# A change to a kernel

A Trainium2 kernel in raw Bass. Each change is traced through the code before it is run; then its result is given, and at the end why.

## The inputs

From the reference program:

~~~python
kernel_name = 'mk_perceiver_d2_seqx_r8_b15bf7'
~~~

The reference program's inputs, by name, type and shape:

~~~text
x: float32 [1, 64, 128]
ctx_1024: float32 [1, 6272, 128]
L0_xattn_Wq: float32 [128, 128]
L0_xattn_bq: float32 [128]
L0_xattn_Wk: float32 [128, 128]
L0_xattn_bk: float32 [128]
L0_xattn_Wv: float32 [128, 128]
L0_xattn_bv: float32 [128]
L0_xattn_Wo: float32 [128, 128]
L0_xattn_bo: float32 [128]
L0_attn_Wq: float32 [16, 64, 128]
L0_attn_bq: float32 [16, 64]
L0_attn_Wk: float32 [16, 64, 128]
L0_attn_bk: float32 [16, 64]
L0_attn_Wv: float32 [16, 64, 128]
L0_attn_bv: float32 [16, 64]
L0_attn_proj: float32 [1024, 128]
L0_ffn_router_w: float32 [128, 8]
L0_ffn_w1: float32 [8, 128, 128]
L0_ffn_w2: float32 [8, 128, 128]
L0_ffn_shared_gate_up: float32 [128, 256]
L0_ffn_shared_down: float32 [128, 128]
L0_ffn_shared_gate_w: float32 [128, 1]
L1_xattn_Wq: float32 [128, 128]
L1_xattn_bq: float32 [128]
L1_xattn_Wk: float32 [128, 128]
L1_xattn_bk: float32 [128]
L1_xattn_Wv: float32 [128, 128]
L1_xattn_bv: float32 [128]
L1_xattn_Wp: float32 [128, 128]
L1_xattn_bp: float32 [128]
L1_xattn_q_gamma: float32 [8]
L1_xattn_q_beta: float32 [8]
L1_xattn_k_gamma: float32 [8]
L1_xattn_k_beta: float32 [8]
L1_attn_qkv_w: float32 [384, 128]
L1_attn_qkv_b: float32 [384]
L1_attn_proj_w: float32 [128, 128]
L1_attn_proj_b: float32 [128]
L1_ffn_gate_w: float32 [128, 32]
L1_ffn_shared_gate_w: float32 [128, 256]
L1_ffn_shared_up_w: float32 [128, 256]
L1_ffn_shared_down_w: float32 [256, 128]
L1_ffn_routed_gate_w: float32 [32, 128, 256]
L1_ffn_routed_up_w: float32 [32, 128, 256]
L1_ffn_routed_down_w: float32 [32, 256, 128]
~~~

## The kernel

This version passes the check below. Parts that the changes do not touch are left out, as marked.

~~~python
from contextlib import ExitStack
import numpy as np
import concourse.bass as bass
from concourse import mybir
F32 = mybir.dt.float32
F32R = mybir.dt.float32r
U32 = mybir.dt.uint32
# ... lines 8 to 13 stand in the diff
S = 6272
H = 16
DH = D // H
NG = 4
HG = H // NG
GC = HG * DH
GQ = HG * T
# ... lines 21 to 23 left out
CW = BT * P
AUG = DH + 1
SH = 16
SD = 64
NP_ = SH // 2
E0, E1 = 8, 32
F0, F1 = 128, 256
# ... lines 31 to 36 stand in the diff
KC = [(0, 2), (2, 4), (4, 7), (7, 10), (10, NB)]
CTX_PIECES = [0, 512, 1536, 3072, 4608, S]
MAXN = 2 * NB
KEYS_AHEAD = 6
STEPS_OF_GROUP = [[0]] + [[b, b + 1] for b in range(1, NB, 2)]
MAX_BANKS = (4, 5, 7)
PROBS = 3
# ... lines 44 to 76 left out
    at = c + KEYS_AHEAD
    return range(done[at - 1] if at else 0, done[at] if c + 1 < NB else NB)
def v_bank(l, c):
    return 2 + c % 2 if l == 0 else c % 4
def width(c):
    return min(CW, S - c * CW)
def tiles(i):
# ... lines 84 to 99 stand in the diff
    return sum(w for _, _, w in PACKS[pack])
NEAR = (3 * S - words("tail1")) // EW
assert (E1 - NEAR) * EW <= words("first") + words("early") + words("late")
def perceiver(nc, ctxT, packs, experts, out):
    with ExitStack() as ctx:
        def sb(name, shape, dt=F32):
            return ctx.enter_context(nc.sbuf_tensor(name, shape, dt))
        def sem(name):
            return ctx.enter_context(nc.semaphore(name))
        ps = ctx.enter_context(nc.psum_tensor("ps", [P, 8, 512], F32))
        arena = sb("arena", [P, 3 * S])
        ctx_sb, khi, klo = arena[:, 0:S], arena[:, S:2 * S], arena[:, 2 * S:3 * S]
        kst = sb("kst", [P, 2, S], F32R)
        qst = sb("qst", [P, NG, GQ], F32R)
        vaug = sb("vaug", [P, NT, H, AUG])
        prob = sb("prob", [P, PROBS, BT * GQ])
        w0 = sb("w0", [P, words("first") + words("early") + words("late")])
# ... lines 117 to 123 stand in the diff
        y = sb("y", [T, D])
        yT2 = sb("yT2", [P, 2 * T])
        attT = sb("attT", [P, T])
        avsb = sb("avsb", [P, GQ])
        eps_col = sb("eps_col", [P, 1])
        mx = sb("mx", [P, 2, NB])
        mneg = sb("mneg", [P, 2])
        mhl = sb("mhl", [P, 2, 2])
        st6 = sb("st6", [T, 6])
        mv = sb("mv", [T, 2])
        lnv = sb("lnv", [T, 1])
        rstd = sb("rstd", [T, 1])
        stat = sb("stat", [P, 4 * 16])
        idx8 = sb("idx8", [P, 8], U32)
        view = {}
        late_at = words("first") + words("early")
        base = {"first": (w0, 0), "early": (w0, words("first")), "late": (w0, late_at), "const": (consts, 0), "rows": (rows, 0),
                "small1": (small1, 0), "raw1": (w0, late_at),
                "tail1": (arena, NEAR * EW)}
        for pack, items in PACKS.items():
            t, at = base[pack]
            for name, r, w in items:
                view[name] = t[0:r, at:at + w]
# ... lines 147 to 156 stand in the diff
        s1_qk, s1_r = scratch[0:T, 0:2 * D], scratch[0:T, 2 * D:6 * D]
        s1_v = sa_k[0:T, 0:H * AUG].rearrange("p (h a) -> p h a", a=AUG)
        SL = (E0 + 2) // 2
        f0_sig, f0_h, f0_hT = (flat[:, k * SL * F0:(k + 1) * SL * F0] for k in range(3))
        vflat = vaug.rearrange("p t h a -> p (t h a)")
        f1_mask, f1_x, f1_h1 = (vflat[:, k * E1 * T:(k + 1) * E1 * T].rearrange("p (e q) -> p e q", e=E1) for k in range(3))
        f1_he = (f1_x, f1_h1)
        f1_u, f1_sig, f1_h = (flat[0:T, k * 2 * F1:(k + 1) * 2 * F1].rearrange("p (w f) -> p w f", w=2) for k in range(3))
        f1_hT, y2, f1_row = flat[:, 1536:1792], flat[:, 1792:1920], flat[:, 1920:1984]
        def expert(e):
            return arena[:, e * EW:(e + 1) * EW] if e < NEAR else w0[:, (e - NEAR) * EW:(e - NEAR + 1) * EW]
        in_pack = {n: sem("in_" + n) for n in PACKS}
# ... lines 169 to 173 left out
        ones_set = sem("ones_set")
# ... lines 175 to 183 left out
        q_ready = sem("q_ready")
# ... lines 185 to 199 left out
        ln_ps = sem("ln_ps")
        ln_yT = sem("ln_yT")
        once = {}
        def nth(tag):
            return int(tag[2:]) + 1
        def ev(name):
            if name not in once:
# ... lines 207 to 212 stand in the diff
            a, b = b0 * CW, min(b1 * CW, S)
            queue.wait_ge(k_split, l * NB + min(b1, NB))
            queue.wait_ge(ones_set, G % 2 + 1)
            if G >= 2:
                queue.wait_ge(scores_done, NB * (G - 2) + b1)
            for r, src in ((0, khi), (LO_Q, khi), (LO_K, klo)):
                to = HR * p + r
                queue.dma_start(kst[to:to + HC, G % 2, a:b].bitcast(F32),
                                src[g * GC + HC * p:g * GC + HC * (p + 1), a:b]).then_inc(in_stack[G % 2][k][p], 16)
        @block.sync
        def _(sp):
            def load(pack):
                t, at = base[pack]
                rmax = max(r for _, r, _ in PACKS[pack])
                sp.dma_start(t[0:rmax, at:at + words(pack)], packs[pack][0:rmax, :]).then_inc(in_pack[pack], 16)
            def stack(l, g, k):
                stack_half(sp, l, g, k, 0)
            def load_experts(i, e0, e1):
                t, at = (arena, e0 * EW) if e0 < NEAR else (w0, (e0 - NEAR) * EW)
# ... lines 232 to 236 left out
            for i in range(len(in_ctx)):
                ctx_piece(i)
                if i == 0:
                    load("early")
            ahead = 2
            for k in range(len(KC) + ahead):
                if k < len(KC):
                    stack(0, 0, k)
                if k >= ahead:
                    stack(0, 1, k - ahead)
            load("raw1")
            load("rows")
            load("small1")
            for g in (2, 3):
                for k in range(len(KC)):
                    stack(0, g, k)
            sp.wait_ge(ev("l1_weights"), 1)
            load("late")
            for g in range(2):
                for k in range(len(KC)):
                    stack(1, g, k)
# ... lines 258 to 263 left out
            for g in (2, 3):
                for k in range(len(KC)):
                    stack(1, g, k)
# ... lines 267 to 269 left out
                        sp.wait_ge(in_stack[s][k][p], 48 * 4)
            load("tail1")
            load_experts(2, first, NEAR)
            sp.wait_ge(ev("out_ready"), 1)
            sp.dma_start(out, x).then_inc(out_stored, 16)
            sp.wait_ge(out_stored, 16)
        @block.gpsimd
# ... lines 277 to 285 stand in the diff
            for k in range(len(KC) + ahead):
                if k < len(KC):
# ... lines 288 to 293 stand in the diff
            pool.wait_ge(av_done, NG * NB)
            nc.gpsimd.memset(flat[:, 0:1024], 0.0).then_inc(ev("qbd_zero"), 1)
            pool.wait_ge(ev("qbd_zero"), 1)
            for c in range(NB):
                a, b = c * CW, c * CW + width(c)
                pool.wait_ge(k_rstd, c + 1)
                nc.gpsimd.tensor_tensor(klo[:, a:b], klo[:, a:b], khi[:, a:b], ALU.mult).then_inc(k_scaled, 1)
                for k, (_, b1) in enumerate(KC):
                    if c == min(b1 + 2, NB - 1):
                        stack(1, 0, k)
            for g in range(1, NG):
                for k in range(len(KC)):
                    stack(1, g, k)
        @block.scalar
        def _(act):
            n = [0]
            def link(ins):
                n[0] += 1
                ins.then_inc(act_step, 1)
                act.wait_ge(act_step, n[0])
            act.dma_start(consts[:, :], packs["const"]).then_inc(in_pack["const"], 16)
            nc.scalar.preload_act_table_set("natural_log_exp_and_others")
            def v_out(l, c):
                k = tiles(c)
                act.wait_ge(v_proj, l * NB + c + 1)
                nc.scalar.activation(vaug[:, BT * c:BT * c + k, :, 0:DH],
                                     ps[:, v_bank(l, c), 0:k * D].rearrange("p (t h d) -> p t h d", t=k, h=H),
# ... lines 321 to 327 left out
            def keys_until(n):
                for step in range(key_step[0], n):
                    c = step // 2
                    if step % 2 == 0 and c < NB:
                        a, b = c * CW, c * CW + width(c)
                        act.wait_ge(k_proj, NB + c + 1)
                        nc.scalar.activation(klo[:, a:b], ps[:, c % 2, 0:width(c)], ACT.Identity, bias=bk1g[:, 0:1],
                                             scale=view["kgb"][:, 0:1])
# ... lines 336 to 362 left out
            act.wait_ge(in_pack["first"], 16)
# ... lines 364 to 369 left out
            act.wait_ge(ev("l1_weights"), 1)
# ... lines 371 to 399 left out
            act.wait_ge(ev("q1_var"), 1)
            link(nc.scalar.activation(q_b, ps[:, 6, 256:256 + NG * T], ACT.Ln, bias=eps_col[:, 0:1]))
            nc.scalar.activation(q_b, q_b, ACT.Exp, scale=-0.5).then_inc(ev("q1_std"), 1)
# ... lines 403 to 407 left out
            nc.scalar.activation(sa_s[:], sa_s[:], ACT.Exp, scale=DH ** -0.5).then_inc(ev("sa1_exp"), 1)
# ... lines 409 to 420 left out
        def _(dve):
            n = [0]
            def link(ins):
                n[0] += 1
                ins.then_inc(dve_step, 1)
                dve.wait_ge(dve_step, n[0])
            V = nc.vector
            def norm(tag, copies=1):
                link(V.bn_stats(st6[:, :], x))
                V.bn_aggr(mv[:, :], st6[:, :]).then_inc(ln_var, 1)
                dve.wait_ge(ln_var, nth(tag))
                dve.wait_ge(ln_std, nth(tag))
                V.tensor_scalar(y[:, :], x, mv[:, 0:1], rstd[:, 0:1], ALU.subtract, ALU.mult).then_inc(ln_y, 1)
# ... lines 434 to 445 stand in the diff
                bnk = MAX_BANKS[s % 3]
                dve.wait_ge(max_made, slots_before(l) + s + 1)
                if kind == "shift":
                    for p in range(2):
                        r = HR * p + SHIFT
                        last = V.tensor_copy(qst[r:r + 2, g, p * P:(p + 1) * P], ps[r:r + 2, bnk, p * P:(p + 1) * P])
                    last.then_inc(shift_ready, 1)
# ... lines 453 to 463 left out
            def shift(reads):
                dve.wait_ge(max_read, reads)
                link(V.tensor_reduce(mneg[:, :], mx[:, :, :], AX, ALU.max))
                link(V.tensor_scalar(mneg[:, :], mneg[:, :], -1.0, None, ALU.mult))
# ... lines 468 to 475 left out
            def keys_until(n):
                for c in range(key_step[0], min(n, NB)):
                    a, b = c * CW, c * CW + width(c)
                    dve.wait_ge(k_scaled, c + 1)
                    V.tensor_scalar(khi[:, a:b].bitcast(F32R), klo[:, a:b], view["kgb"][:, 1:2], None,
                                    ALU.add).then_inc(k_full, 1)
                    dve.wait_ge(k_full, NB + c + 1)
                    V.scalar_tensor_tensor(klo[:, a:b], klo[:, a:b], view["kgb"][:, 1:2], khi[:, a:b],
                                           ALU.add, ALU.subtract).then_inc(k_split, 1)
                    key_step[0] = c + 1
            def split(c):
                a, b = c * CW, c * CW + width(c)
                dve.wait_ge(k_full, c + 1)
                V.scalar_tensor_tensor(klo[:, a:b], ps[:, c % 2, 0:width(c)], view["bk0"], khi[:, a:b],
                                       ALU.add, ALU.subtract).then_inc(k_split, 1)
            def cross(l):
# ... lines 492 to 499 left out
                for n, slots in enumerate(STEP_SLOTS):
# ... lines 501 to 503 left out
                    if j == 0 and g >= 1:
                        copy_acc(G0 + g - 1)
                    if l == 0 and g == NG - 1 and j == 1:
                        dve.wait_ge(ev("l1_wkps"), 1)
                        V.tensor_copy(wk1c[:, :], ps[:, 7, 0:D])
                        V.tensor_copy(bk1c[:, :], ps[:, 7, D:D + 1])
# ... lines 510 to 516 stand in the diff
                o = ps[0:T, 6, GQ:GQ + H * AUG].rearrange("p (h a) -> p h a", a=AUG)
                link(V.reciprocal(stat[0:T, 0:H], o[:, :, DH]))
                att = y[:, :].rearrange("p (h a) -> p h a", a=DH)
                link(V.tensor_tensor(att, o[:, :, 0:DH], stat[0:T, 0:H].unsqueeze(2).to_broadcast([T, H, DH]), ALU.mult))
                V.tensor_tensor(y[:, :], y[:, :], bv, ALU.add).then_inc(ev(f"{tag}_att"), 1)
                link(V.tensor_tensor(x, x, bo, ALU.add))
                dve.wait_ge(ev(f"{tag}_attps"), 1)
                V.tensor_copy(attT[:, :], ps[:, 6, 0:T]).then_inc(ev(f"{tag}_attT"), 1)
                dve.wait_ge(ev(f"{tag}_proj"), 1)
                link(V.tensor_tensor(x, ps[0:T, 6, 128:256], x, ALU.add))
            def shifted_scores(tag):
# ... lines 528 to 530 left out
                link(V.tensor_reduce(stat[:, 0:8], scores3, AX, ALU.max))
                V.tensor_tensor(s3, scores3, stat[:, 0:8].unsqueeze(2).to_broadcast([P, 8, T]),
                                ALU.subtract).then_inc(ev(f"{tag}_shifted"), 1)
            def turned(tag, half):
                dve.wait_ge(ev(f"{tag}_pT"), half + 1)
                V.tensor_copy(sa_pT[0:T, half * 512:(half + 1) * 512], ps[0:T, 4 + half, :]).then_inc(ev(f"{tag}_pTs"), 1)
            V.memset(eps_col[:, :], EPS).then_inc(ev("eps_set"), 1)
# ... lines 538 to 551 stand in the diff
            dve.wait_ge(in_pack["rows"], 16)
            cross_out(0, view["bv0"], view["bo0"], "x0")
            norm("ln1")
            dve.wait_ge(ev("qbd_zero"), 1)
            dve.wait_ge(ev("sa0_q"), 1)
            q3 = sa_q[:].rearrange("p (j c) -> p j c", j=NP_)
            for hh in range(2):
                r = slice(64 * hh, 64 * hh + 64)
                V.tensor_tensor(q3[r, :, r], ps[r, 4, :].rearrange("p (j q) -> p j q", q=T),
                                view["bqa"][r].unsqueeze(2).to_broadcast([64, NP_, T]), ALU.add)
            V.tensor_tensor(sa_k[:].rearrange("p (j q) -> p j q", q=T), ps[:, 5, :].rearrange("p (j q) -> p j q", q=T),
                            view["bka"].unsqueeze(2).to_broadcast([P, NP_, T]), ALU.add).then_inc(ev("sa0_qk"), 1)
# ... lines 564 to 567 left out
            link(V.tensor_reduce(stat[:, 8:16], s3, AX, ALU.add))
            link(V.reciprocal(stat[:, 8:16], stat[:, 8:16]))
            V.tensor_tensor(s3, s3, stat[:, 8:16].unsqueeze(2).to_broadcast([P, 8, T]),
                            ALU.mult).then_inc(ev("sa0_probs"), 1)
# ... lines 572 to 575 left out
            V.tensor_tensor(sa_k[:].rearrange("p (h q) -> p h q", h=SH), ps[:, 6, :].rearrange("p (h q) -> p h q", h=SH),
                            view["bva"].unsqueeze(2).to_broadcast([P, SH, T // 2]), ALU.add).then_inc(ev("sa0_zT"), 1)
            dve.wait_ge(ev("sa0_proj"), 1)
            link(V.scalar_tensor_tensor(x, ps[0:T, 7, 0:D], SD ** -0.5, x, ALU.mult, ALU.add))
# ... lines 580 to 584 left out
            V.tensor_scalar(stat[:, 8:9], stat[:, 24:25], -1.0, None, ALU.mult).then_inc(ev("ffn0_negmax"), 1)
# ... lines 586 to 588 left out
            link(V.scalar_tensor_tensor(stat[:, 40:48], view["iota"][:, 0:E0], stat[:, 33:34], stat[:, 40:48],
                                        ALU.is_equal, ALU.add))
            dve.wait_ge(ev("ffn0_exp"), 1)
            link(V.reciprocal(stat[:, 9:10], stat[:, 9:10]))
            link(V.tensor_scalar(stat[:, 9:10], stat[:, 9:10], 0.5, None, ALU.mult))
            wt = stat[:, 56:56 + SL]
            V.scalar_tensor_tensor(wt[0:T, :], stat[0:T, 0:SL], stat[0:T, 9:10], stat[0:T, 40:40 + SL],
                                   ALU.mult, ALU.mult)
            V.scalar_tensor_tensor(wt[T:P, 0:E0 - SL], stat[T:P, SL:E0], stat[T:P, 9:10], stat[T:P, 40 + SL:48],
                                   ALU.mult, ALU.mult)
            link(V.tensor_scalar(wt[T:P, SL - 2:SL - 1], stat[T:P, 10:11], 0.25, 0.25, ALU.mult, ALU.add))
            dve.wait_ge(ev("ffn0_sig"), 1)
            for k in range(SL):
                r = slice(0, P if k < SL - 1 else T)
                sl = f0_sig[r, k * F0:(k + 1) * F0]
                last = V.tensor_scalar(sl, sl, wt[r, k:k + 1], wt[r, k:k + 1], ALU.mult, ALU.add)
# ... lines 605 to 607 left out
            V.tensor_tensor(f0_h[0:T, up], hid[0:T, up], f0_sig[0:T, up], ALU.mult)
            link(V.tensor_tensor(f0_h[:, 0:(SL - 1) * F0], hid[:, 0:(SL - 1) * F0], f0_sig[:, 0:(SL - 1) * F0], ALU.mult))
            shared = slice((SL - 2) * F0, (SL - 1) * F0)
            V.tensor_tensor(f0_h[T:P, shared], hid[T:P, up], f0_h[T:P, shared], ALU.mult).then_inc(ev("ffn0_h"), 1)
# ... lines 612 to 617 left out
            link(V.tensor_tensor(x, ps[0:T, 4, 0:D], x, ALU.add))
            norm("ln3")
            dve.wait_ge(ev("q1_ps"), 1)
            qa3 = q_a.rearrange("p (g q) -> p g q", g=NG)
            link(V.tensor_tensor(qa3, ps[:, 6, 0:NG * T].rearrange("p (g q) -> p g q", g=NG),
                                 bq1c[:, :].unsqueeze(2).to_broadcast([P, NG, T]), ALU.add))
            V.tensor_tensor(q_b, q_a, q_a, ALU.mult).then_inc(ev("q1_sq"), 1)
            keys_until(NB)
            dve.wait_ge(ev("q1_std"), 1)
# ... lines 627 to 633 stand in the diff
            dve.wait_ge(ev("sa1_qkps"), 1)
            link(V.tensor_tensor(s1_qk, ps[0:T, 4, 0:2 * D], view["bqkv1"][:, 0:2 * D], ALU.add))
            qk = s1_qk.rearrange("p (h a) -> p h a", a=DH)
            r1 = s1_r[:, 0:2 * D].rearrange("p (h a) -> p h a", a=DH)
            r2 = s1_r[:, 2 * D:4 * D].rearrange("p (h a) -> p h a", a=DH)
            half = DH // 2
            V.tensor_tensor(r1, qk, view["cos"].unsqueeze(1).to_broadcast([T, 2 * H, DH]), ALU.mult)
            V.tensor_tensor(r2[:, :, 0:half], qk[:, :, half:DH],
                            view["sin"][:, 0:half].unsqueeze(1).to_broadcast([T, 2 * H, half]), ALU.mult)
            link(V.tensor_tensor(r2[:, :, half:DH], qk[:, :, 0:half],
                                 view["sin"][:, half:DH].unsqueeze(1).to_broadcast([T, 2 * H, half]), ALU.mult))
            V.tensor_tensor(s1_r[:, 0:2 * D], s1_r[:, 0:2 * D], s1_r[:, 2 * D:4 * D], ALU.add).then_inc(ev("sa1_rope"), 1)
            link(V.tensor_tensor(x, x, view["bproj1"], ALU.add))
            dve.wait_ge(ev("sa1_qkT"), 1)
            V.tensor_copy(attT[:, :], ps[:, 7, 0:T])
            for hh in range(2):
                V.tensor_tensor(sa_q[:, hh * 512:(hh + 1) * 512].rearrange("p (h k) -> p h k", k=T),
                                ps[:, 7, T:2 * T].unsqueeze(1).to_broadcast([P, H // 2, T]),
                                view["headmask"][:, hh * H // 2:(hh + 1) * H // 2].unsqueeze(2).to_broadcast([P, H // 2, T]),
                                ALU.mult).then_inc(ev("sa1_qk"), 1)
            V.memset(s1_v[:, :, DH], 1.0)
            dve.wait_ge(ev("sa1_vps"), 1)
            V.tensor_tensor(s1_v[:, :, 0:DH], ps[0:T, 5, 0:D].rearrange("p (h a) -> p h a", a=DH),
                            view["bqkv1"][:, 2 * D:3 * D].rearrange("p (h a) -> p h a", a=DH),
                            ALU.add).then_inc(ev("sa1_vs"), 1)
# ... lines 659 to 661 left out
            o = ps[:, 7, 0:H // 2 * AUG].rearrange("p (j a) -> p j a", a=AUG)
            link(V.reciprocal(stat[:, 0:8], o[:, :, DH]))
            y4 = y[:, :].rearrange("p (j u a) -> p j u a", u=2, a=DH)
            for u in range(2):
                r = slice(64 * u, 64 * u + 64)
                last = V.tensor_tensor(y4[:, :, u, :], o[r, :, 0:DH], stat[r, 0:8].unsqueeze(2).to_broadcast([T, 8, DH]), ALU.mult)
# ... lines 668 to 671 left out
            link(V.tensor_tensor(x, ps[0:T, 6, 128:256], x, ALU.add))
# ... lines 673 to 682 left out
            for e in range(E1):
                V.scalar_tensor_tensor(f1_x[:, e, :], f1_row, view["iota"][:, e:e + 1], yT[:, :],
                                       ALU.is_equal, ALU.mult).then_inc(ev("ffn1_x"), 1)
            dve.wait_ge(ev("top1_tanh"), 1)
            link(V.tensor_scalar(stat[0:T, 10:11], stat[0:T, 8:9], 0.5, 0.5, ALU.mult, ALU.add))
            V.tensor_scalar(stat[0:T, 11:12], stat[0:T, 10:11], 0.5, None, ALU.mult).then_inc(ev("top1_score"), 1)
            link(V.tensor_tensor(stat[0:T, 12:13], stat[0:T, 10:11], stat[0:T, 10:11], ALU.mult))
            dve.wait_ge(ev("shared_tanh"), 1)
            V.tensor_copy(f1_u[:, 1, :], ps[T:P, 5, 0:F1])
            link(V.tensor_scalar(f1_sig[:, 1, :], f1_sig[:, 1, :], 0.5, 0.5, ALU.mult, ALU.add))
            link(V.tensor_tensor(f1_h[:, 1, :], ps[0:T, 5, 0:F1], f1_sig[:, 1, :], ALU.mult))
            V.tensor_tensor(f1_h[:, 1, :], f1_h[:, 1, :], f1_u[:, 1, :], ALU.mult).then_inc(ev("shared_h"), 1)
            EC = 8
            for c in range(E1 // EC):
                es = slice(c * EC, (c + 1) * EC)
                V.tensor_tensor(f1_mask[:, es, :], f1_row.unsqueeze(1).to_broadcast([P, EC, T]),
                                view["iota"][:, es].unsqueeze(2).to_broadcast([P, EC, T]), ALU.is_equal)
# ... lines 700 to 702 left out
            link(V.tensor_scalar(f1_sig[:, 0, :], f1_sig[:, 0, :], 0.5, 0.5, ALU.mult, ALU.add))
            link(V.scalar_tensor_tensor(f1_h[:, 0, :], ps[0:T, 4, 0:F1], stat[0:T, 12:13], f1_sig[:, 0, :],
                                        ALU.mult, ALU.mult))
            V.tensor_tensor(f1_h[:, 0, :], f1_h[:, 0, :], f1_u[:, 0, :], ALU.mult).then_inc(ev("ffn1_h"), 1)
# ... lines 707 to 710 left out
            for a, b in HE_CHUNKS:
                for k in range(2):
                    last = V.tensor_tensor(f1_he[k][:, a:b, :], f1_mask[:, a:b, :],
                                           f1_hT[:, k * T:(k + 1) * T].unsqueeze(1).to_broadcast([P, b - a, T]), ALU.mult)
# ... lines 715 to 718 left out
            V.tensor_tensor(x, ps[0:T, 4, 0:D], x, ALU.add).then_inc(ev("out_ready"), 1)
        @block.tensor
        def _(pe):
            mm = nc.tensor.matmul
            def one(out_, lhsT, rhs, start=True, stop=True):
                return mm(out_, lhsT, rhs, start=start, stop=stop, skip_group_check=True)
# ... lines 725 to 733 left out
            def keep_busy(n):
                for _ in range(n):
                    one(ps[:, 0, 0:2 * P], ident, view["sel"][:, 0:1].to_broadcast([P, 2 * P]))
            def yT_of(tag):
                pe.wait_ge(ln_y, nth(tag))
                nc.tensor.transpose(ps[:, 7, 0:T], y[:, :], ident[0:T, 0:T]).then_inc(ln_ps, 1)
                pe.wait_ge(ln_yT, nth(tag))
            def key_chunk(l, c, w):
# ... lines 742 to 748 left out
                one(ps[:, c % 2, 0:width(c)], w, ctx_sb[:, a:b]).then_inc(k_proj, 1)
            def var_chunk(c):
# ... lines 751 to 754 left out
                one(ps[:, 2 + c % 2, 0:width(c)], view["avg"], khi[:, a:b]).then_inc(k_var, 1)
            def v_chunk(l, c, w):
# ... lines 757 to 759 left out
                for t in range(tiles(c)):
                    a = (BT * c + t) * P
                    last = one(ps[:, v_bank(l, c), t * D:(t + 1) * D], ctx_sb[:, a:a + P], w)
# ... lines 763 to 768 left out
            def max_scores(G, k, p, bnk):
                a, b = k * CW, k * CW + width(k)
                r = slice(HR * p, HR * (p + 1))
                return one(ps[:, bnk, 0:width(k)], qst[r, G % NG, p * P:(p + 1) * P], kst[r, G % 2, a:b])
            def max_slot(l, s):
# ... lines 774 to 780 left out
                if kind == "shift":
                    for p in range(2):
                        r = HR * p + SHIFT
                        last = one(ps[r:r + 2, bnk, p * P:(p + 1) * P], mhl[:, p, :], ident)
# ... lines 785 to 794 left out
            def scores(G, i):
# ... lines 796 to 801 left out
                for t in range(tiles(i)):
                    a = (BT * i + t) * P
                    last = one(dst[:, t * GQ:(t + 1) * GQ], kst[:, G % 2, a:a + P], qst[:, G % NG, :])
                last.then_inc(scores_done, 1)
            def weighted(G, i):
# ... lines 807 to 811 left out
                for p in range(2):
                    for t in range(tiles(i)):
                        h = HG * g + 2 * p
                        last = one(ps[32 * t:32 * t + 2 * AUG, 6, p * P:(p + 1) * P],
# ... lines 816 to 819 left out
            def gather(G):
                g = G % NG
                pe.wait_ge(acc_copied, G + 1)
                for h in range(HG):
                    c = GQ + (HG * g + h) * AUG
                    last = one(ps[0:T, 6, c:c + AUG], avsb[:, h * T:(h + 1) * T],
                               view["sel"][:, (h % 2) * AUG:(h % 2 + 1) * AUG], start=False)
                last.then_inc(o_ready, 1)
            def cross(l):
# ... lines 829 to 832 left out
                for n, slots in enumerate(STEP_SLOTS):
# ... lines 834 to 843 left out
                        weighted(G, i)
                    for s in left:
                        max_slot(l, s)
                    if j == 1 and g >= 1:
                        gather(G0 + g - 1)
                    if l == 0 and g == NG - 1 and j == 1:
                        pe.wait_ge(in_pack["raw1"], 16)
# ... lines 851 to 858 stand in the diff
                gather(G0 + NG - 1)
            def cross_out(w, tag):
                pe.wait_ge(ev(f"{tag}_att"), 1)
                nc.tensor.transpose(ps[:, 6, 0:T], y[:, :], ident[0:T, 0:T]).then_inc(ev(f"{tag}_attps"), 1)
                pe.wait_ge(ev(f"{tag}_attT"), 1)
                one(ps[0:T, 6, 128:256], attT[:, :], w).then_inc(ev(f"{tag}_proj"), 1)
            def causal_mask():
                one(ps[:, 6, :], ident, view["causal"].unsqueeze(1).to_broadcast([P, 8, T]), stop=False)
            def turn_probs(tag, ready, steps=0, busy=0):
                pe.wait_ge(ev(ready), 1)
                for j in range(8):
                    last = nc.tensor.transpose(ps[0:T, 4 + j // 4, (j % 4) * P:(j % 4 + 1) * P], sa_s[:, j * T:(j + 1) * T], ident)
                    if j % 4 == 3:
                        last.then_inc(ev(f"{tag}_pT"), 1)
                keys_until(steps)
                keep_busy(busy)
                pe.wait_ge(ev(f"{tag}_pTs"), 2)
            pe.wait_ge(in_pack["first"], 16)
            key_chunk(0, 0, view["wk0"])
            pe.wait_ge(in_pack["const"], 16)
# ... lines 879 to 886 stand in the diff
                    key_chunk(0, c + KEYS_AHEAD, view["wk0"])
                if c == 0:
                    pe.wait_ge(q_ready, 1)
                if c >= 0:
                    max_pair(0, c)
                for v in v_schedule(c):
                    v_chunk(0, v, view["wv0"])
            pe.wait_ge(v_set, NB)
            pe.wait_ge(v_ones, 1)
            pe.wait_ge(ones_set, 2)
            cross(0)
            keys_until(DONE["out"])
            cross_out(view["wo0"], "x0")
            keys_until(DONE["ln1"])
            yT_of("ln1")
            pe.wait_ge(in_pack["late"], 16)
            for w, bnk in (("wqa", 4), ("wka", 5)):
                for h in range(SH):
                    last = one(ps[64 * (h % 2):64 * (h % 2) + 64, bnk, (h // 2) * T:(h // 2 + 1) * T],
                               view[w][:, h * SD:(h + 1) * SD], yT[:, :])
# ... lines 907 to 910 left out
            for j in range(NP_):
                last = one(ps[:, 6, j * T:(j + 1) * T], sa_q[:, j * P:(j + 1) * P], sa_k[:, j * T:(j + 1) * T],
                           start=False)
            last.then_inc(ev("sa0_scores"), 1)
            for k in range(2):
                last = one(ps[0:T, 4 + k, :], yT[:, :], view["wva"][:, k * 512:(k + 1) * 512])
# ... lines 917 to 920 left out
            for h in range(SH):
                for u in range(2):
                    q0 = (h // 2) * P + (h % 2) * T
                    last = one(ps[64 * u:64 * u + 64, 6, h * (T // 2):(h + 1) * (T // 2)],
# ... lines 925 to 929 left out
            for r in range(NP_):
                last = one(ps[0:T, 7, 0:D], zT[:, r, :], view["proja"][:, r * D:(r + 1) * D],
# ... lines 932 to 935 left out
            one(ps[:, 6, 0:E0 + 1], yT2[:, :], view["router0"]).then_inc(ev("ffn0_logits"), 1)
            hid = ps[:, 4:6, :].rearrange("p a b -> p (a b)")
            for a, b in ((0, 512), (512, SL * F0)):
                for hh in range(2):
                    last = one(hid[64 * hh:64 * hh + 64, a:b], yT[:, :], view["w1"][:, hh * SL * F0 + a:hh * SL * F0 + b])
# ... lines 941 to 943 left out
            nc.tensor.transpose(ps[:, 6, 64:64 + T], f0_h[0:T, (SL - 1) * F0:SL * F0], ident[0:T, 0:T])
            for k in range(SL - 1):
                last = nc.tensor.transpose(ps[:, 7, k * P:(k + 1) * P], f0_h[:, k * F0:(k + 1) * F0], ident)
# ... lines 947 to 949 left out
            for e in range(E0 + 1):
                hh, k = e // SL, e % SL
                last = one(ps[0:T, 4, 0:D], f0_hT[:, k * P + hh * T:k * P + hh * T + T],
                           view["w2"][:, e * D:(e + 1) * D] if e < E0 else view["sdown0"], start=(e == 0), stop=(e == E0))
            last.then_inc(ev("ffn0_y"), 1)
            keys_until(STEPS)
            pe.wait_ge(in_pack["small1"], 16)
            pe.wait_ge(k_sq, NB)
            v_chunk(1, 0, view["wv1"])
# ... lines 959 to 970 stand in the diff
                max_pair(NG, c)
                for v in range(4 + (NB - 4) * c // NB, 4 + (NB - 4) * (c + 1) // NB):
                    v_chunk(1, v, view["wv1"])
            pe.wait_ge(v_set, 2 * NB)
            cross(1)
            keep_busy(2)
            cross_out(view["wp1"], "x1")
            keep_busy(4)
            yT_of("ln4")
            pe.wait_ge(in_pack["tail1"], 16)
            one(ps[0:T, 4, 0:2 * D], yT[:, :], view["wqkv1"][:, 0:2 * D]).then_inc(ev("sa1_qkps"), 1)
            one(ps[0:T, 5, 0:D], yT[:, :], view["wqkv1"][:, 2 * D:3 * D]).then_inc(ev("sa1_vps"), 1)
# ... lines 983 to 985 left out
            for k in range(2):
                last = nc.tensor.transpose(ps[:, 7, k * T:(k + 1) * T], s1_r[:, k * D:(k + 1) * D], ident[0:T, 0:T])
            last.then_inc(ev("sa1_qkT"), 1)
            keep_busy(2)
            for hh in range(2):
                pe.wait_ge(ev("sa1_qk"), hh + 1)
                last = one(ps[64 * hh:64 * hh + 64, 6, :], attT[:, :], sa_q[:, hh * 512:(hh + 1) * 512], start=False)
# ... lines 993 to 996 left out
            for h in range(H):
                hh, j = h // 8, h % 8
                u = 64 * (h % 2)
                last = one(ps[u:u + 64, 7, (h // 2) * AUG:(h // 2 + 1) * AUG], sa_pT[0:T, j * P + hh * T:j * P + hh * T + T],
# ... lines 1001 to 1004 left out
            nc.tensor.transpose(ps[:, 6, 0:T], y[:, :], ident[0:T, 0:T]).then_inc(ev("sa1_oT"), 1)
            pe.wait_ge(ev("sa1_oTs"), 1)
            one(ps[0:T, 6, 128:256], attT[:, :], view["wproj1"]).then_inc(ev("sa1_proj"), 1)
            keep_busy(3)
            yT_of("ln5")
            one(ps[0:T, 6, 0:E1], yT[:, :], view["gate1"]).then_inc(ev("ffn1_logits"), 1)
            keep_busy(2)
            pe.wait_ge(ev("top1_index"), 1)
            one(ps[:, 7, 0:T], stat[0:T, 9:10].to_broadcast([T, P]), ident[0:T, 0:T]).then_inc(ev("index_row"), 1)
            for hh in range(2):
                last = one(ps[64 * hh:64 * hh + 64, 5, 0:F1], yT[:, :], view["sgu1"][:, hh * F1:(hh + 1) * F1])
# ... lines 1016 to 1018 left out
            for e in range(E1):
                pe.wait_ge(ev("ffn1_x"), e + 1)
                for hh in range(2):
                    last = one(ps[64 * hh:64 * hh + 64, 4, 0:F1], f1_x[:, e, :], expert(e)[:, hh * F1:(hh + 1) * F1],
# ... lines 1023 to 1025 left out
            for k in range(2):
                last = nc.tensor.transpose(ps[:, 6, P + k * T:P + (k + 1) * T], f1_h[:, 1, k * P:(k + 1) * P], ident[0:T, 0:T])
            last.then_inc(ev("shared_hT"), 1)
            pe.wait_ge(ev("ffn1_h"), 1)
            for k in range(2):
                last = nc.tensor.transpose(ps[:, 7, P + k * T:P + (k + 1) * T], f1_h[:, 0, k * P:(k + 1) * P], ident[0:T, 0:T])
            last.then_inc(ev("ffn1_hT"), 1)
            pe.wait_ge(ev("shared_hTs"), 1)
            for k in range(2):
                one(ps[64 * k:64 * k + 64, 5, 0:D], f1_hT[:, P + k * T:P + (k + 1) * T], view["sdown1"][:, k * D:(k + 1) * D],
                    start=True, stop=False)
            for e in range(E1):
                for c, (a, b) in enumerate(HE_CHUNKS):
                    if a == e:
                        pe.wait_ge(ev("ffn1_he"), c + 1)
                for k in range(2):
                    last = one(ps[64 * k:64 * k + 64, 5, 0:D], f1_he[k][:, e, :],
                               expert(e)[:, 2 * F1 + k * D:2 * F1 + (k + 1) * D], start=False, stop=(e == E1 - 1))
# ... lines 1044 to 1054 stand in the diff
    same = (head[:, None] == head[None, :]).astype(np.float32) / DH
    cen = np.eye(P, dtype=np.float32) - same
# ... lines 1057 to 1075 stand in the diff
    c["iota"] = np.tile(np.arange(E1, dtype=np.float32), (P, 1))
    half = DH // 2
    freqs = np.float32(1.0) / np.float32(10000.0) ** (np.arange(half, dtype=np.float32) / np.float32(half))
    angle = np.arange(T, dtype=np.float32)[:, None] * freqs[None, :].astype(np.float32)
    cos, sin = np.cos(angle).astype(np.float32), np.sin(angle).astype(np.float32)
    c["cos"] = np.concatenate([cos, cos], axis=1)
    c["sin"] = np.concatenate([-sin, sin], axis=1)
    return c
def _blocks(w, n):
    return w.reshape(n, P, -1).transpose(1, 0, 2).reshape(P, -1)
# ... lines 1086 to 1094 stand in the diff
    for n, m in (("bqa", "bq"), ("bka", "bk")):
        a[n] = i["L0_attn_" + m].reshape(NP_, P).T
    a["bva"] = np.tile(i["L0_attn_bv"].T, (2, 1))
    a["proja"] = _blocks(i["L0_attn_proj"], NP_)
    a["w1"] = np.concatenate([i["L0_ffn_w1"].transpose(1, 0, 2).reshape(P, -1), i["L0_ffn_shared_gate_up"]], axis=1)
    a["w2"] = i["L0_ffn_w2"].transpose(1, 0, 2).reshape(P, -1)
    a["sdown0"] = i["L0_ffn_shared_down"]
    a["router0"] = np.concatenate([i["L0_ffn_router_w"], i["L0_ffn_shared_gate_w"]], axis=1)
    a["x"] = i["x"][0]
    for n, m in (("bv0", "L0_xattn_bv"), ("bo0", "L0_xattn_bo"), ("bv1", "L1_xattn_bv"), ("bp1", "L1_xattn_bp"),
                 ("bproj1", "L1_attn_proj_b"), ("bqkv1", "L1_attn_qkv_b")):
        a[n] = rep(i[m])
# ... lines 1107 to 1113 stand in the diff
    a["sgu1"] = np.concatenate([i["L1_ffn_shared_gate_w"], i["L1_ffn_shared_up_w"]], axis=1)
    a["sdown1"] = _blocks(i["L1_ffn_shared_down_w"], 2)
    packs = {}
    for pack, items in PACKS.items():
        out = np.zeros((P, words(pack)), np.float32)
        at = 0
# ... lines 1120 to 1125 left out
    down = i["L1_ffn_routed_down_w"].reshape(E1, 2, P, D).transpose(2, 0, 1, 3).reshape(P, E1, 2 * D)
    experts = np.concatenate([gate, up, down], axis=2).reshape(P, E1 * EW)
    return np.ascontiguousarray(i["ctx_1024"][0].T), packs, np.ascontiguousarray(experts)
def kernel(**inputs):
    import concourse.bacc as _bacc
    from concourse.bass_utils import run_bass_kernel_spmd as _run
    i = {k: np.asarray(v) for k, v in inputs.items()}
# ... lines 1133 to 1135 left out
    aps = {n: nc.dram_tensor(n, a.shape, mybir.dt.from_np(a.dtype), kind="ExternalInput").ap() for n, a in arrays.items()}
# ... lines 1137 to 1139 left out
    return r.results[0]["out"].reshape(1, T, D)
~~~

## The check

Each version is built for the chip and then run in the instruction-level simulator with its race detector on. The run must end, and the outputs must be finite and agree with the reference within bounds. A version can fail by a data race, a semaphore race, a deadlock, NaN or inf, wrong values, a read of memory that it has not written, or a refusal by the build. The simulator fills memory that was never written with NaN and refuses most reads of bytes that still belong to an earlier tile.

## Change 1, to the kernel above

~~~diff
--- before.py
+++ after.py
@@ -8,6 +8,7 @@
 ALU = mybir.AluOpType
 ACT = mybir.ActivationFunctionType
 AX = mybir.AxisListType.X
+AX2 = mybir.AxisListType.XY
 P = 128
 T = 64
 D = 128
@@ -31,6 +32,8 @@
 EW = 3 * F1
 EPS = 1e-5
 XSCALE = DH ** -0.5
+QROWS = P
+XR = 3 * GC
 HR = 64
 HC = GC // 2
 LO_Q, SHIFT, LO_K = HC, 2 * HC, 3 * HC
@@ -84,16 +87,16 @@
     return min(BT, NT - i * BT)
 HE_CHUNKS = [(0, 2), (2, 8), (8, 16), (16, 24), (24, E1)]
 FIRST = [("wk0", P, D), ("bk0", P, 1)]
-EARLY = [("wv0", P, D), ("wq0x3", P, NG * P), ("bq0x3", P, NG), ("wo0", P, D)]
+EARLY = [("wv0", P, D), ("wq0x3", P, NG * XR), ("bq0x3", XR, NG), ("wo0", P, D)]
 LATE = [("wqa", P, SH * SD), ("wka", P, SH * SD), ("wva", P, SH * SD), ("proja", P, NP_ * D),
         ("bqa", P, NP_), ("bka", P, NP_), ("bva", P, SH),
         ("w1", P, (E0 + 2) * F0), ("w2", P, E0 * D), ("sdown0", P, D), ("router0", P, E0 + 1)]
-CONST = [("ident", P, P), ("avg", P, P), ("sel", P, 2 * AUG), ("fold", P, T), ("hmask", P, HG), ("lowrow", P, 1), ("avgq", P, P),
+CONST = [("ident", P, P), ("avg", P, P), ("sel", P, 2 * AUG), ("fold", P, T),
          ("headmask", P, H), ("causal", P, T), ("iota", P, E1), ("cos", T, DH), ("sin", T, DH),
-         ("qgb", P, 2), ("kgb", P, 2), ("x", T, D)]
+         ("qgb", QROWS, 2), ("kgb", P, 2), ("x", T, D)]
 ROWS = [("bv0", T, D), ("bo0", T, D), ("bv1", T, D), ("bp1", T, D), ("bproj1", T, D), ("bqkv1", T, 3 * D)]
 SMALL1 = [("wv1", P, D), ("wp1", P, D), ("wproj1", P, D), ("gate1", P, E1)]
-RAW1 = [("wk1", P, D), ("wq1", P, D), ("cen", P, P), ("cenq", P, P), ("cen3", P, NG * P), ("bk1", P, 1), ("bq1x3", P, NG)]
+RAW1 = [("wk1", P, D), ("wq1", P, D), ("cen", P, P), ("cen3", P, NG * XR), ("bk1", P, 1), ("bq1x3", XR, NG)]
 TAIL1 = [("wqkv1", P, 3 * D), ("sgu1", P, 2 * F1), ("sdown1", P, 2 * D)]
 PACKS = {"first": FIRST, "early": EARLY, "late": LATE, "const": CONST, "rows": ROWS, "small1": SMALL1, "raw1": RAW1, "tail1": TAIL1}
 def words(pack):
@@ -117,7 +120,10 @@
         consts = sb("consts", [P, words("const")])
         rows = sb("rows", [T, words("rows")])
         small1 = sb("small1", [P, words("small1")])
+        hmask = sb("hmask", [P, HG])
+        lowrow = sb("lowrow", [P, 1])
         wk1c = sb("wk1c", [P, D])
+        rowsof = sb("rowsof", [P, P])
         bk1c = sb("bk1c", [P, 1])
         bk1g = sb("bk1g", [P, 1])
         bq1c = sb("bq1c", [P, NG])
@@ -147,10 +153,10 @@
                 at += w
         ident = view["ident"]
         yT = yT2[:, 0:T]
-        wq1c = view["wq0x3"]
         x = view["x"]
         flat = prob.rearrange("p a b -> p (a b)")
         scratch = flat[:, 2048:3072]
+        wq0s, wq1s = flat[:, 0:NG * P], w0[:, 0:NG * P]
         q_a, q_b = scratch[:, 0:256], scratch[:, 256:512]
         sa_q, sa_k, sa_s = flat[:, 0:1024], flat[:, 1024:1536], flat[:, 1536:2048]
         sa_pT, sa_v = flat[:, 0:1024], scratch[:, 0:1024]
@@ -207,6 +213,12 @@
                 once[name] = sem(name)
             return once[name]
         block = ctx.enter_context(nc.Block())
+        def spread(copy, to, w, n):
+            tv = to[:, 0:n * P].rearrange("k (g s j c) -> k g s j c", g=n, s=2, c=HC)
+            wv = w[:, 0:n * XR].rearrange("k (g u c) -> k g u c", g=n, c=HC)
+            for p in range(2):
+                last = copy(tv[:, :, p], wv[:, :, p].unsqueeze(2).to_broadcast([P, n, HR // HC, HC]))
+            return last
         def stack_half(queue, l, g, k, p):
             G = NG * l + g
             b0, b1 = KC[k]
@@ -277,9 +289,13 @@
         def _(pool):
             def stack(l, g, k):
                 stack_half(pool, l, g, k, 1)
-            for s in range(2):
-                nc.gpsimd.memset(kst[:, s, :].bitcast(F32), 1.0).then_inc(ones_set, 1)
-                pool.wait_ge(ones_set, s + 1)
+            nc.gpsimd.memset(kst[:, 0, :].bitcast(F32), 1.0).then_inc(ones_set, 1)
+            pool.wait_ge(in_pack["const"], 16)
+            spread(nc.gpsimd.tensor_copy, rowsof, ident, 1).then_inc(ev("spread0"), 1)
+            pool.wait_ge(in_pack["early"], 16)
+            spread(nc.gpsimd.tensor_copy, wq0s, view["wq0x3"], NG).then_inc(ev("wq0_spread"), 1)
+            nc.gpsimd.memset(kst[:, 1, :].bitcast(F32), 1.0).then_inc(ones_set, 1)
+            pool.wait_ge(ones_set, 2)
             nc.gpsimd.memset(vaug[:, :, :, DH], 1.0).then_inc(v_ones, 1)
             pool.wait_ge(v_ones, 1)
             ahead = 2
@@ -288,6 +304,9 @@
                     stack(0, 0, k)
                 if k >= ahead:
                     stack(0, 1, k - ahead)
+            pool.wait_ge(in_pack["raw1"], 16)
+            pool.wait_ge(q_ready, 1)
+            spread(nc.gpsimd.tensor_copy, rowsof, view["cen"], 1).then_inc(ev("spread1"), 1)
             for g in (2, 3):
                 for k in range(len(KC)):
                     stack(0, g, k)
@@ -434,12 +453,20 @@
                 dve.wait_ge(ln_ps, nth(tag))
                 V.tensor_copy(yT2[:, 0:copies * T].rearrange("p (c t) -> p c t", t=T),
                               ps[:, 7, 0:T].unsqueeze(1).to_broadcast([P, copies, T])).then_inc(ln_yT, 1)
-            def stack_queries():
-                link(V.tensor_copy(q_b.bitcast(F32R), q_a))
-                link(V.scalar_tensor_tensor(q_a, q_b, view["lowrow"], q_a, ALU.mult, ALU.add))
+            def row_masks():
+                V.tensor_reduce(lowrow[:, 0:1], ident.rearrange("p (s r) -> p s r", s=2)[:, :, LO_Q:LO_Q + HC], AX2, ALU.add, negate=True)
+                heads = ident.rearrange("p (s r h d) -> p s r h d", s=2, h=2, d=DH)
+                for h in range(HG):
+                    last = V.tensor_reduce(hmask[:, h:h + 1], heads[:, h // 2, :, h % 2, :], AX2, ALU.add)
+                link(last)
+                for p in range(2):
+                    V.memset(hmask[HR * p + SHIFT:HR * p + SHIFT + HC, :], 0.0)
+            def stack_queries(q):
+                link(V.tensor_copy(q_b.bitcast(F32R), q))
+                link(V.scalar_tensor_tensor(q_a, q_b, lowrow[:, 0:1], q, ALU.mult, ALU.add))
                 qv = q_a.rearrange("p (g q) -> p g q", g=NG)
                 for h in range(HG):
-                    last = V.tensor_scalar(qst[:, :, h * T:(h + 1) * T], qv, view["hmask"][:, h:h + 1], None, ALU.mult)
+                    last = V.tensor_scalar(qst[:, :, h * T:(h + 1) * T], qv, hmask[:, h:h + 1], None, ALU.mult)
                 last.then_inc(q_ready, 1)
             def max_slot(l, s):
                 kind, g, m = SLOTS[s]
@@ -510,7 +537,7 @@
                         V.tensor_tensor(bk1g[:, :], ps[:, 7, D:D + 1], view["kgb"][:, 0:1], ALU.mult)
                         V.tensor_copy(bq1c[:, :], ps[:, 7, D + 1:D + 1 + NG]).then_inc(ev("l1_wk"), 1)
                         dve.wait_ge(ev("l1_wqps"), 1)
-                        V.tensor_copy(wq1c[:, :], ps[:, 5, :]).then_inc(ev("l1_weights"), 1)
+                        spread(V.tensor_copy, wq1s, ps[:, 5, :], NG).then_inc(ev("l1_weights"), 1)
                 copy_acc(G0 + NG - 1)
             def cross_out(l, bv, bo, tag):
                 dve.wait_ge(o_ready, NG * (l + 1))
@@ -538,14 +565,12 @@
             V.memset(ps[:, 6, :], 0.0).then_inc(zeroed, 1)
             dve.wait_ge(in_pack["const"], 16)
             norm("ln0")
+            row_masks()
             dve.wait_ge(in_pack["first"], 16)
             split(0)
             dve.wait_ge(in_pack["early"], 16)
             dve.wait_ge(ev("q0_ps"), 1)
-            link(V.tensor_tensor(q_a.rearrange("p (g q) -> p g q", g=NG),
-                                 ps[:, 6, 256:256 + NG * T].rearrange("p (g q) -> p g q", g=NG),
-                                 view["bq0x3"].unsqueeze(2).to_broadcast([P, NG, T]), ALU.add))
-            stack_queries()
+            stack_queries(ps[:, 6, 256:256 + NG * T])
             for c in range(1, KEYS_AHEAD):
                 split(c)
             cross(0)
@@ -627,7 +652,7 @@
             link(V.tensor_tensor(q_a, q_a, q_b, ALU.mult))
             link(V.tensor_scalar(q_a, q_a, view["qgb"][:, 0:1], view["qgb"][:, 1:2],
                                  ALU.mult, ALU.add))
-            stack_queries()
+            stack_queries(q_a)
             cross(1)
             cross_out(1, view["bv1"], view["bp1"], "x1")
             norm("ln4")
@@ -851,8 +876,10 @@
                         pe.wait_ge(max_read, READS_OF_LAYER)
                         one(ps[:, 7, 0:D], view["wk1"], view["cen"])
                         one(ps[:, 7, D:D + 1], view["cen"], view["bk1"])
-                        one(ps[:, 7, D + 1:D + 1 + NG], view["cenq"], view["bq1x3"]).then_inc(ev("l1_wkps"), 1)
-                        one(ps[:, 5, :], view["wq1"], view["cen3"]).then_inc(ev("l1_wqps"), 1)
+                        pe.wait_ge(ev("spread1"), 1)
+                        one(ps[:, 7, D + 1:D + 1 + NG], rowsof[0:XR, :],
+                            view["bq1x3"]).then_inc(ev("l1_wkps"), 1)
+                        one(ps[:, 5, 0:NG * XR], view["wq1"], view["cen3"]).then_inc(ev("l1_wqps"), 1)
                     before = here
                 for G, i in before:
                     weighted(G, i)
@@ -879,8 +906,11 @@
             yT_of("ln0")
             pe.wait_ge(in_pack["early"], 16)
             pe.wait_ge(zeroed, 1)
+            pe.wait_ge(ev("spread0"), 1)
+            one(ps[:, 6, 256:256 + NG * T], rowsof[0:XR, :], view["bq0x3"].unsqueeze(2).to_broadcast([XR, NG, T]), stop=False)
+            pe.wait_ge(ev("wq0_spread"), 1)
             for g in range(NG):
-                last = one(ps[:, 6, 256 + g * T:256 + (g + 1) * T], view["wq0x3"][:, g * P:(g + 1) * P], yT[:, :])
+                last = one(ps[:, 6, 256 + g * T:256 + (g + 1) * T], wq0s[:, g * P:(g + 1) * P], yT[:, :], start=False, stop=(g == NG - 1))
             last.then_inc(ev("q0_ps"), 1)
             for c in range(-KEYS_AHEAD, NB):
                 if 0 < c + KEYS_AHEAD < NB:
@@ -959,12 +989,12 @@
             v_chunk(1, 1, view["wv1"])
             yT_of("ln3")
             for g in range(NG):
-                last = one(ps[:, 6, g * T:(g + 1) * T], wq1c[:, g * P:(g + 1) * P], yT[:, :])
+                last = one(ps[:, 6, g * T:(g + 1) * T], wq1s[:, g * P:(g + 1) * P], yT[:, :])
             last.then_inc(ev("q1_ps"), 1)
             pe.wait_ge(k_rstd, NB)
             v_chunk(1, 2, view["wv1"])
             pe.wait_ge(ev("q1_sq"), 1)
-            one(ps[:, 6, 256:256 + NG * T], view["avgq"], q_b).then_inc(ev("q1_var"), 1)
+            one(ps[:, 6, 256:256 + NG * T], view["avg"], q_b).then_inc(ev("q1_var"), 1)
             v_chunk(1, 3, view["wv1"])
             pe.wait_ge(q_ready, 2)
             for c in range(NB):
@@ -1044,11 +1074,6 @@
             last.then_inc(ev("ffn1_d"), 1)
             pe.wait_ge(ev("ffn1_ds"), 1)
             one(ps[0:T, 4, 0:D], view["fold"], y2).then_inc(ev("ffn1_out"), 1)
-def _stacked(w):
-    out = np.zeros((w.shape[0], NG, 2, HR), w.dtype)
-    for r in (0, LO_Q, LO_K):
-        out[:, :, :, r:r + HC] = w.reshape(w.shape[0], NG, 2, HC)
-    return out.reshape(w.shape[0], NG * P)
 def _constants():
     c = {}
     head = np.arange(P) // DH
@@ -1057,19 +1082,11 @@
     c["ident"] = np.eye(P, dtype=np.float32)
     c["avg"] = same
     c["cen"] = cen
-    c["cen3"] = _stacked(cen)
-    row = np.arange(P) % HR
-    piece = row // HC
-    head_q = np.where(piece == SHIFT // HC, -1 - np.arange(P), np.arange(P) // HC * 2 + row % HC // DH)
-    c["avgq"] = (head_q[:, None] == head_q[None, :]).astype(np.float32) / DH
-    c["cenq"] = np.eye(P, dtype=np.float32) - c["avgq"]
+    c["cen3"] = np.concatenate([np.tile(cen[:, g * GC:(g + 1) * GC], (1, 3)) for g in range(NG)], axis=1)
     r = np.arange(P) % 32
     c["sel"] = (r[:, None] == np.arange(2 * AUG)[None, :]).astype(np.float32)
     c["fold"] = (np.arange(P)[:, None] % T == np.arange(T)[None, :]).astype(np.float32)
-    head_row = 2 * (np.arange(P) // HR) + row % HC // DH
-    heads = np.arange(HG)
-    c["hmask"] = ((head_row[:, None] == heads[None, :]) & (piece != SHIFT // HC)[:, None]).astype(np.float32)
-    c["lowrow"] = -(piece == LO_Q // HC).astype(np.float32)[:, None]
+    c["hmask"] = ((np.arange(QROWS)[:, None] % GC) // DH == np.arange(HG)[None, :]).astype(np.float32)
     c["headmask"] = (head[:, None] == np.arange(H)[None, :]).astype(np.float32)
     q, k = np.arange(P)[:, None] % T, np.arange(T)[None, :]
     c["causal"] = np.where(k > q, np.float32(-1e30), np.float32(0)).astype(np.float32)
@@ -1086,9 +1103,10 @@
 def _layout(i):
     a = dict(_constants())
     rep = lambda v: np.broadcast_to(v[None, :], (T, v.shape[0]))
-    b3 = lambda b: _stacked(b[None, :]).reshape(NG, P).T
+    g3 = lambda w: np.concatenate([np.tile(w[:, g * GC:(g + 1) * GC], (1, 3)) for g in range(NG)], axis=1)
+    b3 = lambda b: np.tile(b.reshape(NG, GC).T, (3, 1))
     a["wk0"], a["wv0"], a["wo0"] = i["L0_xattn_Wk"], i["L0_xattn_Wv"], i["L0_xattn_Wo"]
-    a["wq0x3"], a["bq0x3"] = _stacked(i["L0_xattn_Wq"]), b3(i["L0_xattn_bq"])
+    a["wq0x3"], a["bq0x3"] = g3(i["L0_xattn_Wq"]), b3(i["L0_xattn_bq"])
     a["bk0"] = i["L0_xattn_bk"].reshape(P, 1)
     for n, m in (("wqa", "Wq"), ("wka", "Wk"), ("wva", "Wv")):
         a[n] = i["L0_attn_" + m].reshape(SH * SD, D).T
@@ -1107,7 +1125,8 @@
     a["wv1"], a["wp1"] = i["L1_xattn_Wv"].T, i["L1_xattn_Wp"].T
     a["wk1"], a["wq1"] = i["L1_xattn_Wk"], i["L1_xattn_Wq"]
     a["bk1"], a["bq1x3"] = i["L1_xattn_bk"].reshape(P, 1), b3(i["L1_xattn_bq"])
-    a["qgb"] = np.concatenate([_stacked(np.tile(i["L1_xattn_q_" + n], H)[None, :])[0, 0:P, None] for n in ("gamma", "beta")], axis=1)
+    gb = np.stack([np.tile(i["L1_xattn_q_gamma"], H), np.tile(i["L1_xattn_q_beta"], H)], axis=1)
+    a["qgb"] = gb[:QROWS]
     a["kgb"] = np.stack([np.tile(i["L1_xattn_k_gamma"], H), np.tile(i["L1_xattn_k_beta"], H)], axis=1)
     a["wproj1"], a["wqkv1"] = i["L1_attn_proj_w"].T, i["L1_attn_qkv_w"].T
     a["gate1"] = i["L1_ffn_gate_w"]
~~~

### Trace

1. Hunks in order.
- `AX2` is new. `QROWS` = 128 and `XR` = 3·GC = 96, from DH = 8, HG = 4, GC = 32, HC = 16, LO_Q = 16, SHIFT = 32, LO_K = 48.
- Packs: `wq0x3` and `cen3` are [128, 384], `bq0x3` and `bq1x3` are [96, 4]. `hmask`, `lowrow`, `avgq` and `cenq` leave the packs.
- New SBUF tensors: `hmask` [128, 4], `lowrow` [128, 1], `rowsof` [128, 128].
- `wq1c` goes. `wq0s` = `flat[:, 0:512]`, inside `prob`. `wq1s` = `w0[:, 0:512]`.
- New helper `spread`.
- Pool: three spreads (`spread0`, `wq0_spread`, `spread1`), the slot-1 memset moves later, and the `ones_set >= 1` wait goes.
- DVE: `row_masks` is new, `stack_queries` takes `q`, `wq1s` is spread from bank 5, and the layer-0 bias add goes.
- PE: `bq1x3` goes through `rowsof`, bank 5 gets 384 columns, a bias matmul opens bank 6 columns 256:512, and `avg` replaces `avgq`.
- Host: `_stacked` goes; `g3`, `b3` and a new `qgb`.

2. Values of `spread`. `tv` is [128, n, 2, 4, 16] and `wv` is [128, n, 6, 16]. Piece p of the 96 columns is group columns 16p:16p+16, broadcast to all four 16-row pieces of half p. The old layout filled pieces 0, 1, 3 and left piece 2 zero, so piece 2 now holds a copy and must be masked. All 512 columns of `wq0s` and `wq1s` and all 128 of `rowsof` are written.

3. Bias through `rowsof`. With n = 1 and `ident`, `rowsof[k, 64s+16j+c]` = 1 for k = 16s+c. Rows 32:96 are zero, so `rowsof[0:96].T @ bq0x3` gives the bias of group column 16s+c. With `cen`, rows 0:32 carry the head centring and rows 32:96 are zero, since `cen` is block-diagonal in blocks of 8. Both products are right.

4. Accumulation in bank 6. The bias matmul has `start=True` and writes columns 256:512 on 128 partitions. The Trainium skill, PSUM — Partial Sum Buffer, states that such a matmul clears the bank's bits and sets them on its own columns, so the four `start=False` matmuls add onto the bias. `pe.wait_ge(zeroed, 1)` precedes it, and the DVE reads after `q0_ps`. `stack_queries` has one PSUM input per instruction.

5. Masks. `lowrow[p]` = −1 where p % 64 lies in 16:32, as before. `heads` splits 128 as s = 2, r = 4, h = 2, d = 8, so `hmask[p, h]` = 1 where p // 64 = h // 2 and (p % 16) // 8 = h % 2. The memsets zero partitions 32:48 and 96:112, both quadrant starts, after `link(last)`. That matches the old constant.

6. Are the mask memsets ordered before their readers? The two `V.memset(hmask[...], 0.0)` carry no increment. They are followed by `split(0)`, which increments `k_split`, and by two `link` calls in `stack_queries`. Each link waits for the completion of a later instruction on the same DVE queue before `tensor_scalar` reads `hmask`. `lowrow` is written before `link(last)`. Both close on those links.

7. Layer-1 statistics. `avg` groups rows in blocks of 8, which equals `avgq` outside the SHIFT rows. `qgb` is now gamma[p % 8]; each stacked piece is 16 rows, so p % 8 is still the index within the head. SHIFT rows are zeroed by `hmask`. Values agree.

8. `ones_set`. The Pool now issues `memset(kst[:, 0, :]).then_inc(ones_set, 1)`, two waits on pack semaphores, two spreads, `memset(kst[:, 1, :]).then_inc(ones_set, 1)`, then `pool.wait_ge(ones_set, 2)`. SP's first `stack_half` has G = 0 and waits `ones_set >= 1`, then DMAs into `kst[:, 0]`. Can the slot-1 increment meet that wait? The removed `pool.wait_ge(ones_set, 1)` ordered the first increment before the second memset was issued. Nothing replaces it: the waits in between are on `in_pack["const"]` and `in_pack["early"]`, which DMAs raise. The Trainium skill, GPSIMD Engine Reference, states that consecutive Pool instructions are no barrier between the cores, each starting the next instruction when its own share ends. Both memsets give each core the same partitions and each core works in order, so on the chip the first finishes first. No semaphore records that order, so the wait at value 1 has two increments that only queue position separates. SP reaches it only after `k_split >= 2`, which needs `split(1)`, hence `q0_ps`, hence `wq0_spread`. That spread stands on the Pool queue after the first memset, so under in-order Pool completion the first memset is already covered, and the second increment brings the value to 2. The suspicion stays open only if Pool completion is treated as unordered.

9. `wq0s` in `prob`. The Pool writes it after `in_pack["early"]` and PE reads it after `wq0_spread`. The next writer of `prob` slot 0 is the Exp on ACT, which follows scores, which follow `pe.wait_ge(q_ready, 1)`; `q_ready` follows `q0_ps`. The ACT waits themselves are left out. `q_a` and `q_b` sit at 2048:2560, clear of 0:512.

10. `spread1` overwrites `rowsof`. `pool.wait_ge(q_ready, 1)` follows `q0_ps`, which sits on a matmul after the bias matmul. The Trainium skill, TensorE: Matmul & The Clock Gate, states that matmuls complete in program order, so the read is over. `in_pack["raw1"]` covers `cen`. No cycle arises: SP's `load("raw1")` needs only `k_split` up to NB and `ones_set`, and the Pool's earlier stacks need the same. PE waits `spread1` in group 3, long after.

11. `wq1s` in `w0`. `first` is 129 words. `early` is now 128 + 384 + 4 + 128 = 644 words: `wv0` at 129:257, `wq0x3` at 257:641, `bq0x3` at 641:645, `wo0` at 645:773. The write covers 0:512, so `wo0`, read later in `cross_out`, survives. It overwrites `wk0`, `bk0`, `wv0` and part of `wq0x3`. PE read `wk0` and `wv0` before the `l1_wqps` matmul. The Pool read `wq0x3` before `wq0_spread`, which PE waited on. `bk0` at column 128 is read by `split` on DVE, and every split completes before the stacks that feed group 3's scores. ACT waits `in_pack["first"]`; its reading lines are left out, and any such key read precedes `k_full` and the splits. `late` starts at 773 and is clear.

12. Constants of the passing code. `late_at` shrinks by 128 words, so the assertion on experts in `w0` needs a sum. `tail1` = 384 + 512 + 256 = 1152; NEAR = (18816 − 1152) // 768 = 23; the need is 9·768 = 6912. `late` = 4096 + 32 + 1280 + 1024 + 128 + 9 = 6569; with 129 + 644 the total is 7342, enough. SBUF: `w0` loses 128 words, `consts` 133, and new tensors add 133, so the total falls.

13. Legality. The Pool operands are all SBUF. The spread patterns have three free dimensions with partitions in dim 0. The DVE spread reads PSUM and writes fp32. The Trainium skill does not say whether a zero-step moving operand is limited; the [96, 4, 64] operand gives 256 output columns, within one bank. `negate=True` and the XY axis rest on the builder's signature, which is not printed.

14. Weighing. Values, space and the reuse of `rowsof`, `prob` and `w0` all close on printed lines. The open point is the dropped wait in step 8, where SP's `ones_set >= 1` is met by a semaphore with two Pool increments and no wait on `ones_set` between them. The chain `wq0_spread` → `q0_ps` → `split(1)` → `k_split >= 2` places SP's wait behind a later Pool instruction, and each core runs its share in order, so the slot-0 memset is done. The riskiest access is that first DMA into `kst[:, 0]`, closed by `queue.wait_ge(k_split, ...)` through that chain. The forecast is a pass, with a semaphore race as the main alternative.

Verdict before the run: it passes the check (chance of passing: 60 in 100).

### Result

The version passed the check.

## Why change 1 passed

A near version failed with a data race:

~~~text
RaceCondition: Single-core race (core 0)
WRITE(hmask) without proper synchronization with prior op WRITE(hmask) which is DVE instruction #8, but this WRITE is only synchronized with DVE instructions through #5.
Prior Instruction I-1170 : DVE TensorReduce out=[dt.float32@hmask_set:[[4, 128], [1, 1]]] in=[dt.float32@consts_set:[[598, 128], [16, 4], [1, 8]]] op=AluOpType.add axis=AxisListType.XY 
Current Instruction I-1174 : DVE Memset out=[dt.float32@hmask_set+128:[[4, 16], [1, 4]]] mode=Const constant=0 
~~~

From that version to this one:

~~~diff
--- before.py
+++ after.py
@@ -458,5 +458,6 @@
                 heads = ident.rearrange("p (s r h d) -> p s r h d", s=2, h=2, d=DH)
                 for h in range(HG):
-                    V.tensor_reduce(hmask[:, h:h + 1], heads[:, h // 2, :, h % 2, :], AX2, ALU.add)
+                    last = V.tensor_reduce(hmask[:, h:h + 1], heads[:, h // 2, :, h % 2, :], AX2, ALU.add)
+                link(last)
                 for p in range(2):
                     V.memset(hmask[HR * p + SHIFT:HR * p + SHIFT + HC, :], 0.0)
~~~

The change builds `hmask` on the chip: four `V.tensor_reduce` calls write columns 0:4 on all 128 partitions, then two `V.memset` calls overwrite partitions 32:48 and 96:112 with zero. These are two writers of the same bytes on one engine, and the zero has to land last, because `spread` now fills the SHIFT piece with a copy of the queries and only the mask removes it. `link(last)` keeps this right: the last reduce increments `dve_step` on completion and the DVE waits before issuing the memsets.

The near version lacks that line. Its message names the pair: I-1170, the reduce into `hmask` column 0, and I-1174, the memset at `hmask_set+128`, which is partition 32 times 4 columns, over 16 partitions. The memset was synchronized only through DVE instruction #5, while the reduce is #8.

The deciding rule comes from the message: queue order on the DVE does not order two writes to the same bytes; a wait or an explicit drain must cover the earlier one. The Trainium skill, VectorE: DVE Perf Modes, measures this hazard for a read after a write and says one intervening operation removes it, whereas the message flags a pair with three reduces in between. Harm on the chip is not run.

The trace in hindsight. Step 5 touches the deciding place: it put the memsets "after `link(last)`", though as a value check and not as a write-after-write question. The count of step 12, "`consts` 133", stands: `hmask` 4, `lowrow` 1 and `avgq` 128 sum to 133, and 598 words remain as in the message. Step 14 is false where it says that the reuse of `prob` and `w0` closes "on printed lines", since steps 9 and 11 themselves say that ACT lines they need are left out. The pass settles, for the simulator only, the `ones_set` doubt of step 8 and the memset-to-reader order of step 6; it also settles the builder doubts of step 13 (`negate=True`, XY axis, zero-step moving operand). Steps 9 and 11 rested on left-out ACT lines.

To carry over. When a change builds a constant on the chip by a full write followed by a partial overwrite on the same engine, other than PE, check that a wait that covers the earlier write, for example on it or on a later instruction of that engine, or an explicit drain stands before the overwrite, as well as before the first reader.
